# A change to a kernel

A Trainium2 kernel in raw Bass. Each change is traced through the code before it is run; then its result is given, and at the end why.

## The inputs

From the reference program:

~~~python
kernel_name = 'mk_macaron_d1_jaxref_r8_b209a5'
~~~

The reference program's inputs, by name, type and shape:

~~~text
L0_attn_hidden_states: float32 [4, 256, 256]
L0_attn_Wq: float32 [256, 256]
L0_attn_Wk: float32 [256, 256]
L0_attn_Wv: float32 [256, 256]
L0_attn_Wo: float32 [256, 256]
L0_attn_learnable_bias: float32 [32, 128]
L0_attn_softmax_offset: float32 [32]
L0_ffn_gate_w: float32 [64, 256]
L0_ffn_w_gate: float32 [64, 256, 176]
L0_ffn_w_up: float32 [64, 256, 176]
L0_ffn_w_down: float32 [64, 176, 256]
L0_ffn_sw_gate: float32 [256, 352]
L0_ffn_sw_up: float32 [256, 352]
L0_ffn_sw_down: float32 [352, 256]
~~~

## The kernel

This version passes the check below. Parts that the changes do not touch are left out, as marked.

~~~python
from contextlib import ExitStack
import numpy as np
import concourse.bass as bass
from concourse import mybir
F32 = mybir.dt.float32
BF16 = mybir.dt.bfloat16
U32 = mybir.dt.uint32
ALU = mybir.AluOpType
ACT = mybir.ActivationFunctionType
AX_X = mybir.AxisListType.X
P = 128
B, S, DM = 4, 256, 256
T = B * S
NT = T // P
KC = DM // P
NH, HD = 32, 8
MAXB = 128
E, TOPK, I = 64, 6, 176
CAP = 32
IS = 2 * I
EC = P // CAP
NC = E // EC
KEPT = 4
RING = 6
AHEAD = 3
ILO, IHI = P, I - P
SCRATCH = NT * CAP * E // 2
EPS = 1e-5
PAD = 3.0e38
MASKED = -1.0e30
FAR = 100000.0
NF = 4
RW = NF * EC + 3
NQUAD = T // S * NH // 4
SH = [P, P, IS - 2 * P]
class Chunk:
    def __init__(self, i, scale, c):
        self.i, self.scale, self.c = i, scale, c
    def times(self, k, plus=0):
        return self.i * (self.scale * k) + k * (self.c + plus)
    def rounds(self, of, k, plus=0):
        return self.i * (self.scale // of * k) + k * (self.c // of + plus)
    def after(self, k):
        return Chunk(self.i, self.scale, self.c + k)
    def below(self, k):
        return isinstance(self.i, int) and self.c < k
def wait_count(eng, sem, value):
    if isinstance(value, int) and value <= 0:
        return
    eng.wait_ge(sem, value)
# ... lines 51 to 67 left out
def norm_scalar(act, m, s):
    act.wait_ge(s.var_ready, 1)
    act.activation(m.std[:, :], m.var_eps[:, :], ACT.Sqrt).then_inc(s.std_ready, 1)
    for half in range(2):
        act.wait_ge(s.xnT_psum, 2 * half + 1)
        act.copy(m.xnT[:, 0, half * 512:half * 512 + 512], m.bank[2 * half][:, :]).then_inc(s.xnT_act, 1)
def norm_tensor(pe, m, s):
    for half in range(2):
        for q in range(4):
            t = 4 * half + q
            pe.wait_ge(s.xn_ready, t + 1)
            for c in range(KC):
                ins = pe.transpose(m.bank[2 * half + c][:, q * P:q * P + P],
                                   m.xn[:, t, c * P:c * P + P], m.ident[:, :])
                if q == 3:
                    ins.then_inc(s.xnT_psum, 1)
def norm_tile_moments(vec, m, s, t):
    vec.bn_stats(m.stats[:, t, :], m.x[:, t, :]).then_inc(s.stats_done, 1)
    vec.wait_ge(s.stats_done, t + 1)
    vec.bn_aggr(m.moments[:, t, :], m.stats[:, t, :]).then_inc(s.moments_done, 1)
    vec.wait_ge(s.moments_done, t + 1)
    vec.tensor_scalar(m.var_eps[:, t:t + 1], m.moments[:, t, 1:2], EPS, None, ALU.add).then_inc(s.var_ready, 1)
def norm_tile_scale(vec, m, s, t):
    vec.wait_ge(s.std_ready, t + 1)
    vec.reciprocal(m.rstd[:, t:t + 1], m.std[:, t:t + 1]).then_inc(s.rstd_ready, 1)
    vec.wait_ge(s.rstd_ready, t + 1)
    vec.scalar_tensor_tensor(out=m.shift[:, t:t + 1], in0=m.moments[:, t, 0:1], scalar=-1.0, in1=m.rstd[:, t:t + 1],
                             op0=ALU.mult, op1=ALU.mult).then_inc(s.shift_ready, 1)
def norm_tiles_scalar(act, m, s):
    def rows(t):
        act.wait_ge(s.shift_ready, t + 1)
        act.activation(m.xn[:, t, :], m.x[:, t, :], ACT.Identity, bias=m.shift[:, t:t + 1],
                       scale=m.rstd[:, t:t + 1]).then_inc(s.xn_ready, 1)
    def copies(half):
        for c in range(KC):
            act.wait_ge(s.xnT_psum, 2 * half + c + 1)
            act.copy(m.xnT[:, c, half * 512:half * 512 + 512], m.bank[2 * half + c][:, :])\
               .then_inc(s.xnT_act, 1)
    for t in range(NT):
        act.wait_ge(s.var_ready, t + 1)
        act.activation(m.std[:, t:t + 1], m.var_eps[:, t:t + 1], ACT.Sqrt).then_inc(s.std_ready, 1)
        if t > 0:
            rows(t - 1)
        if t == 5:
            copies(0)
    rows(NT - 1)
    copies(1)
class NormSems:
    def __init__(self, sem):
        self.stats_done = sem("stats_done")
        self.moments_done = sem("moments_done")
        self.var_ready = sem("var_ready")
        self.std_ready = sem("std_ready")
        self.rstd_ready = sem("rstd_ready")
        self.shift_ready = sem("shift_ready")
        self.xn_ready = sem("xn_ready")
        self.xnT_psum = sem("xnT_psum")
        self.xnT_vec = sem("xnT_vec")
        self.xnT_act = sem("xnT_act")
def load_expert_chunk(sp, w, slot, loaded, n):
    chunk = slice(n, n + 1)
    sp.dma_start(slot.gu, w.w_gu[chunk].squeeze(0)).then_inc(loaded, 16)
    sp.dma_start(slot.lo, w.w_lo[chunk].squeeze(0)).then_inc(loaded, 16)
    sp.dma_start(slot.hi, w.w_hi[chunk].squeeze(0)).then_inc(loaded, 16)
def first_chunks(sp, w, m, loaded):
    for n in range(KEPT):
        load_expert_chunk(sp, w, m.slots[n], loaded[n], n)
def zero_table(eng, w, m, tiles, table_zeroed):
    table_tiles = w.table.rearrange("(t p k) d -> t p k d", p=P, k=TOPK)
    for t in tiles:
        eng.dma_start(table_tiles[t], m.zeros[:, :].unsqueeze(1).to_broadcast([P, TOPK, DM]))\
           .then_inc(table_zeroed, 16)
def feed_forward(nc, w, m, sems, tag, weights_loaded, gathered, scattered, table_zeroed, first,
                 attention_loaded):
    last = not first
    with ExitStack() as ctx:
        def sb(name, shape, dt=F32):
            return ctx.enter_context(nc.sbuf_tensor(f"{tag}_{name}", shape, dt))
        def sem(name):
            return sems(name)
        flat_onehot = m.scratch[:, :]
        onehot = flat_onehot.bitcast(BF16).rearrange("p (t c e) -> p t c e", t=NT, c=CAP)
        width, down_width = EC * KC * 2 * I, EC * DM
        slots = m.slots + [
            WeightSlot(sb("w_gu4", [P, width]), sb("w_lo4", [ILO, down_width]), sb("w_hi4", [IHI, down_width])),
            WeightSlot(flat_onehot[:, 0:width], flat_onehot[:, width:width + down_width],
                       flat_onehot[0:IHI, width + down_width:width + 2 * down_width])]
# ... lines 155 to 181 left out
        h = sb("h", [P, 2, I])
        hT = sb("hT", [P, 2, 2 * P])
        y = sb("y", [P, 2, DM])
        total = y
        s = NormSems(sem)
        after = NormSems(lambda name: sem(f"after_{name}")) if first else None
        (x_loaded, small_loaded, consts_ready, zeros_ready, pads_ready, xn_stored, logits_psum,
         logits_sb, top_ready, replaced_ready, chosen_ready, shifted_ready, expl_ready, esum_ready, rsum_ready,
         probs_ready, weight_ready, scan_ready, counts_psum, unchosen_ready, place_ready, onehot_ready, fact_ready,
         rest_ready, slots_psum, slot_sums_ready, own_ready, slot_step, slots_ready, sh_up_psum, sh_silu_ready,
         sh_hT_ready, sh_y_psum, sh_added, xgT_psum, xgT_ready, gu_psum, silu_ready, h_ready, hT_psum, hT_ready,
         y_psum, y_ready, total_ready, x_ready, out_stored, mask_ready) = [sem(n) for n in (
             "x_loaded small_loaded consts_ready zeros_ready pads_ready xn_stored logits_psum "
             "logits_sb top_ready replaced_ready chosen_ready shifted_ready expl_ready esum_ready rsum_ready "
             "probs_ready weight_ready scan_ready counts_psum unchosen_ready place_ready onehot_ready fact_ready "
             "rest_ready slots_psum slot_sums_ready own_ready slot_step slots_ready sh_up_psum sh_silu_ready "
             "sh_hT_ready sh_y_psum sh_added xgT_psum xgT_ready gu_psum silu_ready h_ready hT_psum hT_ready "
             "y_psum y_ready total_ready x_ready out_stored mask_ready").split()]
        choices_loaded = [sem(f"choices_loaded{i}") for i in range(4)]
        bank = m.bank
        logits_bank = bank[4][:, :].rearrange("p (t e) -> p t e", e=E)
# ... lines 203 to 214 left out
        def _(sp):
            if first:
                for t in range(NT):
                    sp.dma_start(m.x[:, t, :], x_tiles[t]).then_inc(x_loaded, 16)
                sp.dma_start(m.gate[:, :, :], w.gate_t.rearrange("(c p) e -> p c e", p=P)).then_inc(small_loaded, 16)
                sp.dma_start(m.sh_gate[:, :, :], w.sw_gate.rearrange("(c p) i -> p c i", p=P)).then_inc(small_loaded, 16)
                sp.dma_start(m.sh_up[:, :, :], w.sw_up.rearrange("(c p) i -> p c i", p=P)).then_inc(small_loaded, 16)
                sp.dma_start(m.sh_down[:, 0:2, :],
                             w.sw_down[0:2 * P, :].rearrange("(c p) d -> p c d", p=P)).then_inc(small_loaded, 16)
                sp.dma_start(m.sh_down[0:SH[2], 2, :], w.sw_down[2 * P:IS, :]).then_inc(small_loaded, 16)
                first_chunks(sp, w, m, weights_loaded)
            else:
                load_expert_chunk(sp, w, slots[4], weights_loaded[4], 4)
            for t in range(NT):
                if first:
                    sp.wait_ge(s.xn_ready, t + 1)
                sp.dma_start(xn_tiles[t], m.xn[:, t, :]).then_inc(xn_stored, 16)
            if first:
                sp.wait_ge(gathered[AHEAD - 1], 16)
                zero_table(sp, w, m, range(NT // 2, NT), table_zeroed)
                load_expert_chunk(sp, w, slots[4], weights_loaded[4], 4)
            sp.wait_ge(slots_psum, 1)
            if first:
                w_qkv, w_o = attention_weights(m)
                sp.dma_start(w_qkv, w.w_qkv.rearrange("(c p) n -> p c n", p=P)).then_inc(attention_loaded, 16)
                sp.dma_start(w_o, w.w_o.rearrange("(c p) n -> p c n", p=P)).then_inc(attention_loaded, 16)
            load_expert_chunk(sp, w, slots[5], weights_loaded[5], 5)
            for n in range(RING, NC):
                sp.wait_ge(weights_loaded[n % RING], 48 * (n // RING))
                sp.wait_ge(y_psum, n + 1 - RING)
                load_expert_chunk(sp, w, slots[n % RING], weights_loaded[n % RING], n)
            for p in range(2):
                sp.wait_ge(scattered[p], 16 * (NC // 2))
            for t in range(NT):
                if t >= 4:
                    sp.wait_ge(total_ready, t - 3)
                sp.dma_start(choice_rows[t % 4], table_tiles[t].rearrange("p k d -> p (k d)"))\
                  .then_inc(choices_loaded[t % 4], 16)
            if last:
                for t in range(NT):
                    sp.wait_ge(x_ready, t + 1)
                    sp.dma_start(out_tiles[t], m.x[:, t, :]).then_inc(out_stored, 16)
                sp.wait_ge(out_stored, 16 * NT)
        @block.gpsimd
        def _(pool):
            if first:
                pool.memset(m.ident[:, :], 0.0).then_inc(zeros_ready, 1)
                pool.memset(m.triangle[:, :], 1.0).then_inc(zeros_ready, 1)
                pool.memset(m.resets[:, :, :], 1.0).then_inc(zeros_ready, 1)
                pool.memset(m.zeros[:, :], 0.0).then_inc(zeros_ready, 1)
                pool.wait_ge(zeros_ready, 4)
                pool.affine_select(out=m.ident[:, :], in_=m.ident[:, :], compare_op=ALU.not_equal, fill=1.0,
                                   base=0, pattern=[[-1, P]], channel_multiplier=1).then_inc(consts_ready, 1)
                pool.affine_select(out=m.triangle[:, :], in_=m.triangle[:, :], compare_op=ALU.is_gt, fill=0.0,
                                   base=0, pattern=[[1, P]], channel_multiplier=-1).then_inc(consts_ready, 1)
                pool.memset(m.ones[:, :], 1.0).then_inc(consts_ready, 1)
                pool.memset(m.resets[:, :, 0:1], 0.0).then_inc(consts_ready, 1)
                pool.wait_ge(consts_ready, 1)
                pool.tensor_copy(m.by_expert[:, :].rearrange("p (e c) -> p e c", e=EC),
                                 m.ident[:, :].rearrange("p (c e) -> p e c", e=EC)).then_inc(consts_ready, 1)
            token = facts[:, :, :, NF * EC:]
            pool.iota(token[:, :, :, 0], pattern=[[0, NT], [0, NC]], base=0, channel_multiplier=1,
                      allow_small_or_imprecise_dtypes=True).then_inc(rest_ready, 1)
            pool.iota(token[:, :, :, 1], pattern=[[P, NT], [0, NC]], base=0, channel_multiplier=0,
                      allow_small_or_imprecise_dtypes=True).then_inc(rest_ready, 1)
            pool.memset(token[:, :, :, 2], 1.0).then_inc(rest_ready, 1)
            weight = expl[:, :, :].rearrange("p t (e n) -> p t n e", n=NC)
            pool.wait_ge(scan_ready, 1)
            pool.tensor_tensor(facts[:, :, :, 0:EC], rank[:, :].rearrange("p (t e n) -> p t n e", n=NC, e=EC),
                              chosen[:, :, :].rearrange("p t (e n) -> p t n e", n=NC),
                              ALU.subtract).then_inc(fact_ready, 1)
            for part in range(1, NF):
                pool.wait_ge(probs_ready, 2 * part - 1 if part > 1 else 1)
                f = facts[:, :, :, part * EC:(part + 1) * EC]
                pool.tensor_copy(f, weight).then_inc(fact_ready, 1)
                if part < NF - 1:
                    pool.wait_ge(fact_ready, part + 1)
                    pool.tensor_tensor(weight, weight, f, ALU.subtract).then_inc(probs_ready, 2)
            pool.wait_ge(xn_stored, 16 * NT)
            pool.wait_ge(slots_ready, 2)
            def gather(n):
                if n >= AHEAD:
                    pool.wait_ge(xgT_psum, n + 1 - AHEAD)
                pool.indirect_dma_start(
                    out=xg[n % AHEAD], out_offset=None, in_=xn_rows,
                    in_offset=bass.IndirectOffsetOnAxis(ap=gather_index[:, n:n + 1], axis=0),
                    bounds_check=T - 1, oob_is_err=False).then_inc(gathered[n % AHEAD], 16)
            for n in range(AHEAD):
                gather(n)
            for n in range(NC):
                if n + AHEAD < NC:
                    gather(n + AHEAD)
                pool.wait_ge(y_ready, n + 1)
                if n == 0:
                    pool.wait_ge(table_zeroed, 16 * NT)
                pool.indirect_dma_start(
                    out=w.table, out_offset=bass.IndirectOffsetOnAxis(ap=scatter_index[:, n:n + 1], axis=0),
                    in_=y[:, n % 2, :], in_offset=None,
                    bounds_check=T * TOPK - 1, oob_is_err=False).then_inc(scattered[n % 2], 16)
        @block.scalar
        def _(act):
            if first:
                norm_scalar(act, m, s)
                act.wait_ge(zeros_ready, 4)
                zero_table(act, w, m, range(NT // 2), table_zeroed)
            act.wait_ge(logits_psum, 1)
            act.copy(logits[:, :, 0:E], logits_bank).then_inc(logits_sb, 1)
            act.wait_ge(shifted_ready, 1)
            act.activation(expl[:, :, :], shifted[:, :, :], ACT.Exp).then_inc(expl_ready, 1)
            def shared_silu(k):
                act.wait_ge(sh_up_psum, k + 1)
                if k >= 2:
                    act.wait_ge(sh_hT_ready, k - 1)
                rows = SH[k % 3]
                act.activation(sh_silu[0:rows, k % 2, :], sh_up_banks[k][0][0:rows, :], ACT.Silu)\
                   .then_inc(sh_silu_ready, 1)
            for k in range(3):
                shared_silu(k)
            def gate(n):
                par = n.c % 2
                act.wait_ge(gu_psum, n.times(1, 1))
                wait_count(act, h_ready, n.times(1, -1))
                act.activation(gsilu[:, par, :], gu_banks[par][:, 0:I], ACT.Silu).then_inc(silu_ready, 1)
            def weigh(n):
                par = n.c % 2
                act.wait_ge(y_psum, n.times(1, 1))
                wait_count(act, scattered[par], n.rounds(2, 16))
                act.activation(y[:, par, :], y_banks[par][:, 0:DM], ACT.Copy,
                               scale=slot_weight[:, bass.ds(n.times(1), 1)]).then_inc(y_ready, 1)
            def step(n):
                gate(n)
                if not n.below(1):
                    weigh(n.after(-1))
            for c in range(3):
                step(Chunk(0, 2, c))
                shared_silu(3 + c)
            with act.Fori(0, (NC - 4) // 2) as i:
                for c in (3, 4):
                    step(Chunk(i, 2, c))
            step(Chunk(0, 2, NC - 1))
            weigh(Chunk(0, 2, NC - 1))
            if first:
                norm_tiles_scalar(act, m, after)
        @block.vector
        def _(vec):
            vec.memset(logits[:, :, E:E + 2], PAD).then_inc(pads_ready, 1)
            if first:
                vec.memset(m.own_mask[:, :], 0.0).then_inc(mask_ready, 1)
                vec.wait_ge(mask_ready, 1)
                for e in range(EC):
                    vec.memset(m.own_mask[e * CAP:(e + 1) * CAP, e:e + 1], 1.0).then_inc(mask_ready, 1)
                vec.wait_ge(mask_ready, 1 + EC)
                vec.wait_ge(x_loaded, 16 * NT)
                norm_vector(vec, m, s)
# ... lines 369 to 443 left out
            def take_rows(n):
                par = n.c % 2
                vec.wait_ge(xgT_psum, n.times(1, 1))
                wait_count(vec, gu_psum, n.times(1, -1))
                vec.tensor_copy(xgT[:, par, :], rows_banks[par][:, 0:KC * P]).then_inc(xgT_ready, 1)
# ... lines 449 to 460 left out
            def step(n):
                multiply(n)
                if n.below(NC - 1) or not isinstance(n.i, int):
                    take_rows(n.after(1))
                take_hidden(n)
# ... lines 466 to 492 left out
        def _(pe):
# ... lines 494 to 514 left out
            def shared_down(half):
                pe.wait_ge(sh_hT_ready, 3 * half + 3)
                for t in range(4):
                    to = sh_y_banks[half][t // 2][:, t % 2 * DM:t % 2 * DM + DM]
                    for part in range(3):
                        ins = pe.matmul(to, sh_hT[0:SH[part], part, t * P:t * P + P],
                                        m.sh_down[0:SH[part], part, :], start=(part == 0), stop=(part == 2))
                ins.then_inc(sh_y_psum, 1)
# ... lines 523 to 572 left out
            def down(n):
                par, slot = n.c % 2, n.c % RING
                pe.wait_ge(hT_ready, n.times(2, 1))
                wait_count(pe, y_ready, n.times(1, -1))
                for e in range(EC):
                    rows = slice(e * CAP, (e + 1) * CAP)
                    wide = slice(e * DM, (e + 1) * DM)
                    pe.matmul(y_banks[par][rows, 0:DM], hT[:, par, e * CAP:(e + 1) * CAP], slots[slot].lo[:, wide],
                              start=True, stop=False)
                    ins = pe.matmul(y_banks[par][rows, 0:DM], hT[0:IHI, par, P + e * CAP:P + (e + 1) * CAP],
                                    slots[slot].hi[:, wide], start=False, stop=True)
                ins.then_inc(y_psum, 1)
            def step(n):
                up(n)
                if not n.below(1):
                    down(n.after(-1))
                if n.below(NC - 1) or not isinstance(n.i, int):
                    rows_in(n.after(1))
                hidden(n)
            rows_in(Chunk(0, RING, 0))
            for c in range(3):
                step(Chunk(0, RING, c))
                if c == 0:
                    pe.wait_ge(slot_sums_ready, 2)
                    pe.wait_ge(sh_added, 2)
                shared_up(3 + c)
            with pe.Fori(0, (NC - 4) // RING) as i:
# ... lines 600 to 602 left out
            down(Chunk(0, RING, NC - 1))
            shared_down(1)
            if first:
                norm_tensor(pe, m, after)
def attention_weights(m):
    at = SCRATCH - KC * 4 * DM
    return (m.scratch[:, at:at + KC * 3 * DM].rearrange("p (c n) -> p c n", c=KC),
            m.scratch[:, at + KC * 3 * DM:].rearrange("p (c n) -> p c n", c=KC))
def attention(nc, w, m, used, next_weights_loaded, next_table_zeroed, attention_loaded):
    with ExitStack() as ctx:
        def sb(name, shape, dt=F32):
            return ctx.enter_context(nc.sbuf_tensor(f"at_{name}", shape, dt))
        def sem(name):
            return ctx.enter_context(nc.semaphore(f"at_{name}"))
        w_qkv, w_o = attention_weights(m)
        rope_cos = sb("rope_cos", [P, 2, 2, HD])
        rope_sin = sb("rope_sin", [P, 2, 2, HD])
        qk = m.scratch[:, 0:NT * 2 * DM].rearrange("p (t q n) -> p t q n", t=NT, q=2)
        v = sb("v", [P, NT, NH, HD + 1])
        bias_rows = sb("bias_rows", [NH, MAXB + S])
        bias = sb("bias", [P, 2, 8, S])
        offset = sb("offset", [P, NH])
        neg_offset = sb("neg_offset", [P, NH])
# ... lines 626 to 639 left out
        heads_out = sb("heads_out", [P, 2, 2, 4 * HD])
        attn, attnT = m.xn, m.xnT
        s = NormSems(sem)
        (small_loaded, rows_masked, rows_loaded, rows_stored, pad_ready, neg_off_ready,
         ones_ready, qkv_psum, cos_done, sin_done, qk_ready, v_ready, staged, v_staged, qkT_psum, qkT_ready,
         s_psum, scored, exp_done, pT_psum, pT_vec, pT_act, pv_psum, outT_ready, turned_psum, off_in, off_ready,
         den_ready, rden_ready,
         quad_out, attn_stored, attnT_psum, attnT_vec, attnT_act, o_psum, x_ready) = [sem(n) for n in (
             "small_loaded rows_masked rows_loaded rows_stored pad_ready neg_off_ready "
             "ones_ready qkv_psum cos_done sin_done qk_ready v_ready staged v_staged qkT_psum qkT_ready "
             "s_psum scored exp_done pT_psum pT_vec pT_act pv_psum outT_ready turned_psum off_in off_ready "
             "den_ready rden_ready "
             "quad_out attn_stored attnT_psum attnT_vec attnT_act o_psum x_ready").split()]
        bias_loaded = [sem(f"bias_loaded{i}") for i in range(2)]
        bank = m.bank
# ... lines 655 to 659 left out
        def _(sp):
            sp.dma_start(rope_cos[:, :, :, :].rearrange("p t q c -> p (t q c)"), w.rope_cos).then_inc(small_loaded, 16)
            sp.dma_start(rope_sin[:, :, :, :].rearrange("p t q c -> p (t q c)"), w.rope_sin).then_inc(small_loaded, 16)
            sp.dma_start(offset[:, :], w.offset.partition_broadcast(P)).then_inc(small_loaded, 16)
            sp.wait_ge(rows_masked, 2)
            sp.dma_start(bias_rows[:, P:2 * P], w.bias_reversed).then_inc(rows_loaded, 16)
            sp.wait_ge(rows_loaded, 16)
            sp.dma_start(w.bias_dram.rearrange("p h r -> h p r"),
                         bias_rows[:, :].unsqueeze(1).to_broadcast([NH, P, 3 * P])).then_inc(rows_stored, 16)
            sp.wait_ge(rows_stored, 16)
            for o in range(NH // 8):
                wait_count(sp, scored, (o - 1) * B * 8 * 2)
                skewed = bass.AP(w.bias_dram.tensor, o * 8 * 3 * P + P - 1, [[NH * 3 * P - 1, P], [3 * P, 8], [1, S]])
                sp.dma_start(bias[:, o % 2, :, :], skewed).then_inc(bias_loaded[o % 2], 16)
                if o == 1:
                    first_chunks(sp, w, m, next_weights_loaded)
                    zero_table(sp, w, m, range(NT), next_table_zeroed)
        @block.gpsimd
        def _(pool):
            pool.sem_clear(range(min(used), max(used) + 1))
            pool.memset(bias_rows[:, 0:P], 0.0).then_inc(rows_masked, 1)
            pool.memset(bias_rows[:, 2 * P:3 * P], MASKED).then_inc(rows_masked, 1)
            pool.memset(qk_pad[:, :, :, :, :, :], 0.0).then_inc(pad_ready, 1)
            pool.memset(v_quad[:, :, :, :, :], 0.0).then_inc(pad_ready, 1)
            pool.memset(v[:, :, :, HD:HD + 1], 1.0).then_inc(ones_ready, 1)
            pool.memset(heads_out[:, :, :, :], 0.0).then_inc(attn_stored, 1)
            for t in range(NT):
                pool.wait_ge(cos_done, t + 1)
                pool.wait_ge(sin_done, 2 * t + 2)
                pool.tensor_tensor(qk[:, t, :, :].rearrange("p q n -> p (q n)"), by_cos[:, t % 2, :],
                                   by_sin[:, t % 2, :], ALU.add).then_inc(qk_ready, 1)
            pool.wait_ge(qk_ready, NT)
            pool.wait_ge(v_ready, NT)
            pool.wait_ge(pad_ready, 2)
            pool.wait_ge(ones_ready, 1)
            def stage_heads(o, j):
                wait_count(pool, qkT_psum, o * 8 + (j - 1))
                for tile in range(2):
                    src = qk[:, bass.ds(j // 2 * 2 + tile, 1), :, bass.ds(o * 64 + j % 2 * 32, 32)]\
                        .rearrange("p a q (g d) -> p (a q) g d", g=4)
                    pool.tensor_copy(qk_pad[:, j % 2, tile, :, :, 0:HD], src).then_inc(staged, 1)
            def stage_values(o, j):
                wait_count(pool, pv_psum, o * 8 + (j - 1))
                src = v[:, j // 2 * 2:j // 2 * 2 + 2, bass.ds(o * 8 + j % 2 * 4, 4), :]
                pool.tensor_copy(v_quad[:, j % 2, :, :, 0:HD + 1], src).then_inc(v_staged, 1)
            def store(o, j):
                pool.wait_ge(quad_out, o * 8 + (j + 1))
                pool.tensor_copy(attn[:, j // 2 * 2:j // 2 * 2 + 2, bass.ds(o * 64 + j % 2 * 32, 32)],
                                 heads_out[:, j % 2, :, :]).then_inc(attn_stored, 1)
            def behind(step, o, j, lag):
                if j >= lag:
                    step(o, j - lag)
                elif not isinstance(o, int):
                    step(o - 1, j - lag + 8)
            def octet(o):
                for j in range(2 * B):
                    stage_heads(o, j)
                    behind(stage_values, o, j, 2)
                    behind(store, o, j, 4)
            octet(0)
            with pool.Fori(1, NH // 8) as o:
                octet(o)
            for j in (6, 7):
                stage_values(NH // 8 - 1, j)
            for j in range(4, 8):
                store(NH // 8 - 1, j)
# ... lines 726 to 736 left out
        def exists(number):
            return not isinstance(number, int) or number >= 0
        def last_round(i):
            return isinstance(i, int) and i == NQUAD // 2 - 1
        @block.scalar
        def _(act):
            for t in range(NT):
                act.wait_ge(qkv_psum, t + 1)
                act.copy(v[:, t, :, 0:HD], bank[6 + t % 2][:, 0:DM].rearrange("p (h d) -> p h d", d=HD))\
                   .then_inc(v_ready, 1)
            def take_qkT(quad, q2):
                act.wait_ge(qkT_psum, quad + 1)
                wait_count(act, s_psum, quad * 2 - 2)
                act.copy(qkT[:, q2, :, :, :].rearrange("p t q n -> p (t q n)"), qk_bank[:, :])\
                   .then_inc(qkT_ready, 1)
            def take_off(quad, q2):
                act.wait_ge(off_in, quad + 1)
                act.activation(off_exp[:, q2, :, :], off_shift[:, q2, :, :], ACT.Exp).then_inc(off_ready, 1)
            def take_outT(quad, q2):
                act.wait_ge(pv_psum, quad + 1)
                wait_count(act, turned_psum, quad - 1)
                act.copy(heads_outT[:, q2, :], outT_sums).then_inc(outT_ready, 1)
            def take_probsT(i, p):
                wait_count(act, pv_psum, i * 2 + (p // 2 - 1))
                act.wait_ge(pT_psum, i * 8 + (2 * p + 2))
                act.copy(probsT[:, (2 * p + 1) % 8, :], probs_banks[1][:, 0:P + S]).then_inc(pT_act, 1)
            def pair(i, p, o):
                n = i * 4 + p
                if p == 0 or p == 2 and not last_round(i):
                    take_qkT(i * 2 + (p // 2 + 1), 1 - p // 2)
                wait_count(act, pT_psum, n * 2 - 6)
                for k in (2 * p, 2 * p + 1):
                    act.wait_ge(scored, i * 16 + (2 * k + 2))
                    act.activation(probs[:, k, 0:P], neg_scores[:, k % 4, 0:P], ACT.Exp,
                                   bias=neg_max[:, k, 0:1], scale=-1.0).then_inc(exp_done, 1)
                    act.activation(probs[:, k, P:P + S], neg_scores[:, k % 4, P:P + S], ACT.Exp,
                                   bias=neg_max[:, k, 1:2], scale=-1.0).then_inc(exp_done, 1)
                if exists(n - 2):
                    take_probsT(i, p - 2)
                if p % 2 == 0:
                    if exists(i * 2 + (p // 2 - 2)):
                        take_outT(i * 2 + (p // 2 - 2), p // 2)
                    if exists(i * 2 + (p // 2 - 1)):
                        take_off(i * 2 + (p // 2 - 1), 1 - p // 2)
            take_qkT(0, 0)
            by_pairs(act, pair)
            take_probsT(NQUAD // 2, -2)
            take_outT(NQUAD - 2, 0)
            take_off(NQUAD - 1, 1)
            take_probsT(NQUAD // 2, -1)
            take_outT(NQUAD - 1, 1)
            for half in range(2):
                act.wait_ge(attnT_psum, 2 * half + 1)
                act.copy(attnT[:, 0, half * 512:half * 512 + 512], bank[2 * half][:, :]).then_inc(attnT_act, 1)
            norm_tiles_scalar(act, m, s)
        @block.vector
        def _(vec):
            vec.wait_ge(small_loaded, 16 * 3)
            vec.tensor_scalar(neg_offset[:, :], offset[:, :], -1.0, None, ALU.mult).then_inc(neg_off_ready, 1)
            for t in range(NT):
                vec.wait_ge(qkv_psum, t + 1)
                if t >= 2:
                    vec.wait_ge(qk_ready, t - 1)
                src = bank[4 + t % 2][:, :].rearrange("p (q h d) -> p q h d", q=2, d=HD)
                cos = rope_cos[:, t % 2, :, :].unsqueeze(2)
                sin = rope_sin[:, t % 2, :, :].unsqueeze(2)
                to_cos = by_cos[:, t % 2, :].rearrange("p (q h d) -> p q h d", q=2, d=HD)
                to_sin = by_sin[:, t % 2, :].rearrange("p (q h d) -> p q h d", q=2, d=HD)
                half = HD // 2
                vec.tensor_tensor(to_sin[:, :, :, 0:half], src[:, :, :, half:HD],
                                  sin[:, :, :, 0:half].to_broadcast([P, 2, NH, half]), ALU.mult).then_inc(sin_done, 1)
                vec.tensor_tensor(to_sin[:, :, :, half:HD], src[:, :, :, 0:half],
                                  sin[:, :, :, half:HD].to_broadcast([P, 2, NH, half]), ALU.mult).then_inc(sin_done, 1)
                vec.tensor_tensor(to_cos, src, cos.to_broadcast([P, 2, NH, HD]), ALU.mult).then_inc(cos_done, 1)
            def take_probsT(i, p):
                n = i * 4 + p
                wait_count(vec, pv_psum, i * 2 + (p // 2 - 1))
                vec.wait_ge(pT_psum, n * 2 + 1)
                vec.tensor_copy(probsT[:, 2 * p % 8, :], probs_banks[0][:, 0:P + S]).then_inc(pT_vec, 1)
# ... lines 816 to 866 left out
            for t in range(NT):
                vec.wait_ge(o_psum, t + 1)
                vec.tensor_tensor(m.x[:, t, :], bank[4 + t % 2][:, 0:DM], m.x[:, t, :], ALU.add).then_inc(x_ready, 1)
                vec.wait_ge(x_ready, t + 1)
                norm_tile_moments(vec, m, s, t)
                if t > 0:
                    norm_tile_scale(vec, m, s, t - 1)
            norm_tile_scale(vec, m, s, NT - 1)
        @block.tensor
        def _(pe):
            pe.wait_ge(attention_loaded, 16 * 2)
            for t in range(NT):
                if t >= 2:
                    pe.wait_ge(cos_done, t - 1)
                    pe.wait_ge(v_ready, t - 1)
                rows = slice(t * P, t * P + P)
                for c in range(KC):
                    pe.matmul(bank[4 + t % 2][:, :], m.xnT[:, c, rows], w_qkv[:, c, 0:2 * DM],
                              start=(c == 0), stop=(c == KC - 1))
                for c in range(KC):
                    ins = pe.matmul(bank[6 + t % 2][:, 0:DM], m.xnT[:, c, rows], w_qkv[:, c, 2 * DM:3 * DM],
                                    start=(c == 0), stop=(c == KC - 1))
                ins.then_inc(qkv_psum, 1)
            pe.wait_ge(cos_done, NT)
            pe.wait_ge(v_ready, NT)
            def turn_heads(quad, q2):
                pe.wait_ge(staged, quad * 2 + 2)
                wait_count(pe, qkT_ready, quad)
                for tile in range(2):
                    for which in range(2):
                        at = (2 * tile + which) * P
                        ins = pe.transpose(qk_bank[:, at:at + P],
                                           qk_pad[:, q2, tile, which, :, :].rearrange("p g r -> p (g r)"),
                                           m.ident[:, :])
                ins.then_inc(qkT_psum, 1)
            def score(i, p):
                q2 = p // 2
# ... lines 904 to 979 left out
    def __init__(self, gu, lo, hi):
        self.gu, self.lo, self.hi = gu[:, :], lo[:, :], hi[:, :]
class OnChip:
    def __init__(self, sb, bank):
        self.bank = bank
        self.x = sb("x", [P, NT, DM])
        self.xn = sb("xn", [P, NT, DM])
        self.xnT = sb("xnT", [P, KC, T])
        self.stats = sb("stats", [P, NT, 6])
        self.moments = sb("moments", [P, NT, 2])
        self.var_eps = sb("var_eps", [P, NT])
        self.std = sb("std", [P, NT])
        self.rstd = sb("rstd", [P, NT])
        self.shift = sb("shift", [P, NT])
        self.gate = sb("gate", [P, KC, E])
        self.sh_gate = sb("sh_gate", [P, KC, IS])
        self.sh_up = sb("sh_up", [P, KC, IS])
        self.sh_down = sb("sh_down", [P, 3, DM])
        self.slots = [WeightSlot(sb(f"w_gu{i}", [P, EC * KC * 2 * I]), sb(f"w_lo{i}", [ILO, EC * DM]),
                                 sb(f"w_hi{i}", [IHI, EC * DM])) for i in range(KEPT)]
        self.scratch = sb("scratch", [P, SCRATCH])
        self.ident = sb("ident", [P, P])
        self.by_expert = sb("by_expert", [P, P])
        self.triangle = sb("triangle", [P, P], BF16)
        self.ones = sb("ones", [P, P], BF16)
        self.resets = sb("resets", [P, NT, E])
        self.own_mask = sb("own_mask", [P, EC])
        self.zeros = sb("zeros", [P, DM])
class Dram:
    def __init__(self, nc, given, out):
        self.x = given["x"]
        self.gate_t = given["gate_t"]
        self.w_gu, self.w_lo, self.w_hi = given["w_gu"], given["w_lo"], given["w_hi"]
        self.sw_gate, self.sw_up, self.sw_down = given["sw_gate"], given["sw_up"], given["sw_down"]
        self.w_qkv, self.w_o = given["w_qkv"], given["w_o"]
        self.bias_reversed, self.offset = given["bias_reversed"], given["offset"]
        self.rope_cos, self.rope_sin = given["rope_cos"], given["rope_sin"]
        self.out = out
        self.xn_dram = nc.dram_tensor("xn_rows", [T, DM], F32).ap()
        self.table = nc.dram_tensor("choice_table", [T * TOPK, DM], F32).ap()
        self.bias_dram = nc.dram_tensor("bias_rows_dram", [P, NH, 3 * P], F32).ap()
def build(nc, given, out):
    w = Dram(nc, given, out)
    with ExitStack() as ctx:
        def sb(name, shape, dt=F32):
            return ctx.enter_context(nc.sbuf_tensor(name, shape, dt))
        m = OnChip(sb, [ctx.enter_context(nc.psum_tensor(f"bank{i}", [P, 512], F32)) for i in range(8)])
        loaded = [[ctx.enter_context(nc.semaphore(f"ff{f}_weights{i}")) for i in range(RING)] for f in range(2)]
        gathered, scattered = ([[ctx.enter_context(nc.semaphore(f"ff{f}_{name}{i}")) for i in range(depth)]
                                for f in range(2)] for name, depth in (("gathered", AHEAD), ("scattered", 2)))
        table_zeroed = [ctx.enter_context(nc.semaphore(f"ff{f}_table_zeroed")) for f in range(2)]
        ff_sems = {}
        def ff_sem(name):
            if name not in ff_sems:
                ff_sems[name] = ctx.enter_context(nc.semaphore(f"ff_{name}"))
            return ff_sems[name]
        attention_loaded = ctx.enter_context(nc.semaphore("attention_loaded"))
        feed_forward(nc, w, m, ff_sem, "ff0", loaded[0], gathered[0], scattered[0], table_zeroed[0],
                     True, attention_loaded)
        attention(nc, w, m, [x.num for x in ff_sems.values()], loaded[1], table_zeroed[1], attention_loaded)
        feed_forward(nc, w, m, ff_sem, "ff1", loaded[1], gathered[1], scattered[1], table_zeroed[1],
                     False, attention_loaded)
def rope_tables():
    half = HD // 2
    freq = 1.0 / 10000.0 ** (np.arange(half, dtype=np.float32) / np.float32(half))
    angle = np.outer(np.arange(S, dtype=np.float32), freq.astype(np.float32)).astype(np.float32)
    cos = np.concatenate([np.cos(angle), np.cos(angle)], axis=1)
    sin = np.concatenate([-np.sin(angle), np.sin(angle)], axis=1)
    scale = np.array([HD ** -0.5, 1.0], dtype=np.float32)
    def lay(table):
        table = table.astype(np.float32).reshape(2, P, 1, HD) * scale.reshape(1, 1, 2, 1)
        return np.ascontiguousarray(table.transpose(1, 0, 2, 3).reshape(P, 4 * HD).astype(np.float32))
    return lay(cos), lay(sin)
def kernel(**inputs):
# ... lines 1054 to 1073 left out
    for name, value in laid.items():
        value = np.ascontiguousarray(value)
        arrays[f"in_{name}"] = value
        given[name] = nc.dram_tensor(f"in_{name}", value.shape, mybir.dt.from_np(value.dtype),
                                     kind="ExternalInput").ap()
    build(nc, given, nc.dram_tensor("out_x", [B, S, DM], F32, kind="ExternalOutput").ap())
# ... lines 1080 to 1082 left out
~~~

## The check

Each version is built for the chip and then run in the instruction-level simulator with its race detector on. The run must end, and the outputs must be finite and agree with the reference within bounds. A version can fail by a data race, a semaphore race, a deadlock, NaN or inf, wrong values, a read of memory that it has not written, or a refusal by the build. The simulator fills memory that was never written with NaN and refuses most reads of bytes that still belong to an earlier tile.

## Change 1, to the kernel above

~~~diff
--- before.py
+++ after.py
@@ -112,6 +112,52 @@
             copies(0)
     rows(NT - 1)
     copies(1)
+def raw_qk(m, t):
+    return m.slots[t // 4].gu[:, t % 4 * 2 * DM:(t % 4 + 1) * 2 * DM]
+def raw_v(m, t, tiles=1):
+    return m.slots[2].gu[:, t * DM:(t + tiles) * DM]
+def project_tiles_scalar(act, m, s, qkv_psum, qkv_copied):
+    def turn(t):
+        act.wait_ge(s.shift_ready, t + 1)
+        act.activation(m.xn[:, t, :], m.x[:, t, :], ACT.Identity, bias=m.shift[:, t:t + 1],
+                       scale=m.rstd[:, t:t + 1]).then_inc(s.xn_ready, 1)
+        act.wait_ge(s.xnT_psum, t + 1)
+        act.copy(m.xnT[:, :, t * P:t * P + P], m.bank[t % 2][:, 0:KC * P].rearrange("p (c n) -> p c n", c=KC))\
+           .then_inc(s.xnT_act, 1)
+    def take(t):
+        act.wait_ge(qkv_psum, t + 1)
+        act.copy(raw_qk(m, t), m.bank[2 + t % 2][:, :]).then_inc(qkv_copied, 1)
+        act.copy(raw_v(m, t), m.bank[4 + t % 2][:, 0:DM]).then_inc(qkv_copied, 1)
+    for t in range(NT):
+        act.wait_ge(s.var_ready, t + 1)
+        act.activation(m.std[:, t:t + 1], m.var_eps[:, t:t + 1], ACT.Sqrt).then_inc(s.std_ready, 1)
+        if t >= 1:
+            turn(t - 1)
+        if t >= 2:
+            take(t - 2)
+    turn(NT - 1)
+    take(NT - 2)
+    take(NT - 1)
+def project_tiles_tensor(pe, m, s, attention_loaded, sh_added, qkv_psum, qkv_copied):
+    w_qkv, _ = attention_weights(m)
+    pe.wait_ge(attention_loaded, 16 * 2)
+    pe.wait_ge(sh_added, 4)
+    for t in range(NT):
+        pe.wait_ge(s.xn_ready, t + 1)
+        for c in range(KC):
+            ins = pe.transpose(m.bank[t % 2][:, c * P:c * P + P], m.xn[:, t, c * P:c * P + P], m.ident[:, :])
+        ins.then_inc(s.xnT_psum, 1)
+        pe.wait_ge(s.xnT_act, t + 1)
+        if t >= 2:
+            pe.wait_ge(qkv_copied, 2 * (t - 1))
+        rows = slice(t * P, t * P + P)
+        for c in range(KC):
+            pe.matmul(m.bank[2 + t % 2][:, :], m.xnT[:, c, rows], w_qkv[:, c, 0:2 * DM],
+                      start=(c == 0), stop=(c == KC - 1))
+        for c in range(KC):
+            ins = pe.matmul(m.bank[4 + t % 2][:, 0:DM], m.xnT[:, c, rows], w_qkv[:, c, 2 * DM:3 * DM],
+                            start=(c == 0), stop=(c == KC - 1))
+        ins.then_inc(qkv_psum, 1)
 class NormSems:
     def __init__(self, sem):
         self.stats_done = sem("stats_done")
@@ -138,7 +184,7 @@
         eng.dma_start(table_tiles[t], m.zeros[:, :].unsqueeze(1).to_broadcast([P, TOPK, DM]))\
            .then_inc(table_zeroed, 16)
 def feed_forward(nc, w, m, sems, tag, weights_loaded, gathered, scattered, table_zeroed, first,
-                 attention_loaded):
+                 attention_loaded, bias_stored):
     last = not first
     with ExitStack() as ctx:
         def sb(name, shape, dt=F32):
@@ -182,6 +228,7 @@
         h = sb("h", [P, 2, I])
         hT = sb("hT", [P, 2, 2 * P])
         y = sb("y", [P, 2, DM])
+        bias_rows = sb("bias_rows", [NH, MAXB + S]) if first else None
         total = y
         s = NormSems(sem)
         after = NormSems(lambda name: sem(f"after_{name}")) if first else None
@@ -190,13 +237,15 @@
          probs_ready, weight_ready, scan_ready, counts_psum, unchosen_ready, place_ready, onehot_ready, fact_ready,
          rest_ready, slots_psum, slot_sums_ready, own_ready, slot_step, slots_ready, sh_up_psum, sh_silu_ready,
          sh_hT_ready, sh_y_psum, sh_added, xgT_psum, xgT_ready, gu_psum, silu_ready, h_ready, hT_psum, hT_ready,
-         y_psum, y_ready, total_ready, x_ready, out_stored, mask_ready) = [sem(n) for n in (
+         y_psum, y_ready, total_ready, x_ready, out_stored, mask_ready,
+         rows_masked, rows_loaded, qkv_psum, qkv_copied) = [sem(n) for n in (
              "x_loaded small_loaded consts_ready zeros_ready pads_ready xn_stored logits_psum "
              "logits_sb top_ready replaced_ready chosen_ready shifted_ready expl_ready esum_ready rsum_ready "
              "probs_ready weight_ready scan_ready counts_psum unchosen_ready place_ready onehot_ready fact_ready "
              "rest_ready slots_psum slot_sums_ready own_ready slot_step slots_ready sh_up_psum sh_silu_ready "
              "sh_hT_ready sh_y_psum sh_added xgT_psum xgT_ready gu_psum silu_ready h_ready hT_psum hT_ready "
-             "y_psum y_ready total_ready x_ready out_stored mask_ready").split()]
+             "y_psum y_ready total_ready x_ready out_stored mask_ready "
+             "rows_masked rows_loaded qkv_psum qkv_copied").split()]
         choices_loaded = [sem(f"choices_loaded{i}") for i in range(4)]
         bank = m.bank
         logits_bank = bank[4][:, :].rearrange("p (t e) -> p t e", e=E)
@@ -223,6 +272,8 @@
                              w.sw_down[0:2 * P, :].rearrange("(c p) d -> p c d", p=P)).then_inc(small_loaded, 16)
                 sp.dma_start(m.sh_down[0:SH[2], 2, :], w.sw_down[2 * P:IS, :]).then_inc(small_loaded, 16)
                 first_chunks(sp, w, m, weights_loaded)
+                sp.wait_ge(rows_masked, 2)
+                sp.dma_start(bias_rows[:, P:2 * P], w.bias_reversed).then_inc(rows_loaded, 16)
             else:
                 load_expert_chunk(sp, w, slots[4], weights_loaded[4], 4)
             for t in range(NT):
@@ -250,6 +301,13 @@
                     sp.wait_ge(total_ready, t - 3)
                 sp.dma_start(choice_rows[t % 4], table_tiles[t].rearrange("p k d -> p (k d)"))\
                   .then_inc(choices_loaded[t % 4], 16)
+                if first and t >= NT // 2:
+                    if t == NT // 2:
+                        sp.wait_ge(rows_loaded, 16)
+                    copies = w.bias_dram.rearrange("(n p) h r -> n h p r", n=NT)
+                    for part in (2 * t - NT, 2 * t + 1 - NT):
+                        sp.dma_start(copies[part], bias_rows[:, :].unsqueeze(1).to_broadcast([NH, P // NT, 3 * P]))\
+                          .then_inc(bias_stored, 16)
             if last:
                 for t in range(NT):
                     sp.wait_ge(x_ready, t + 1)
@@ -272,6 +330,8 @@
                 pool.wait_ge(consts_ready, 1)
                 pool.tensor_copy(m.by_expert[:, :].rearrange("p (e c) -> p e c", e=EC),
                                  m.ident[:, :].rearrange("p (c e) -> p e c", e=EC)).then_inc(consts_ready, 1)
+                pool.memset(bias_rows[:, 0:P], 0.0).then_inc(rows_masked, 1)
+                pool.memset(bias_rows[:, 2 * P:3 * P], MASKED).then_inc(rows_masked, 1)
             token = facts[:, :, :, NF * EC:]
             pool.iota(token[:, :, :, 0], pattern=[[0, NT], [0, NC]], base=0, channel_multiplier=1,
                       allow_small_or_imprecise_dtypes=True).then_inc(rest_ready, 1)
@@ -354,7 +414,7 @@
             step(Chunk(0, 2, NC - 1))
             weigh(Chunk(0, 2, NC - 1))
             if first:
-                norm_tiles_scalar(act, m, after)
+                project_tiles_scalar(act, m, after, qkv_psum, qkv_copied)
         @block.vector
         def _(vec):
             vec.memset(logits[:, :, E:E + 2], PAD).then_inc(pads_ready, 1)
@@ -603,23 +663,22 @@
             down(Chunk(0, RING, NC - 1))
             shared_down(1)
             if first:
-                norm_tensor(pe, m, after)
+                project_tiles_tensor(pe, m, after, attention_loaded, sh_added, qkv_psum, qkv_copied)
 def attention_weights(m):
     at = SCRATCH - KC * 4 * DM
     return (m.scratch[:, at:at + KC * 3 * DM].rearrange("p (c n) -> p c n", c=KC),
             m.scratch[:, at + KC * 3 * DM:].rearrange("p (c n) -> p c n", c=KC))
-def attention(nc, w, m, used, next_weights_loaded, next_table_zeroed, attention_loaded):
+def attention(nc, w, m, used, next_weights_loaded, next_table_zeroed, bias_stored):
     with ExitStack() as ctx:
         def sb(name, shape, dt=F32):
             return ctx.enter_context(nc.sbuf_tensor(f"at_{name}", shape, dt))
         def sem(name):
             return ctx.enter_context(nc.semaphore(f"at_{name}"))
-        w_qkv, w_o = attention_weights(m)
+        _, w_o = attention_weights(m)
         rope_cos = sb("rope_cos", [P, 2, 2, HD])
         rope_sin = sb("rope_sin", [P, 2, 2, HD])
         qk = m.scratch[:, 0:NT * 2 * DM].rearrange("p (t q n) -> p t q n", t=NT, q=2)
         v = sb("v", [P, NT, NH, HD + 1])
-        bias_rows = sb("bias_rows", [NH, MAXB + S])
         bias = sb("bias", [P, 2, 8, S])
         offset = sb("offset", [P, NH])
         neg_offset = sb("neg_offset", [P, NH])
@@ -640,13 +699,13 @@
         heads_out = sb("heads_out", [P, 2, 2, 4 * HD])
         attn, attnT = m.xn, m.xnT
         s = NormSems(sem)
-        (small_loaded, rows_masked, rows_loaded, rows_stored, pad_ready, neg_off_ready,
-         ones_ready, qkv_psum, cos_done, sin_done, qk_ready, v_ready, staged, v_staged, qkT_psum, qkT_ready,
+        (small_loaded, pad_ready, neg_off_ready,
+         ones_ready, cos_done, sin_done, qk_ready, v_ready, staged, v_staged, qkT_psum, qkT_ready,
          s_psum, scored, exp_done, pT_psum, pT_vec, pT_act, pv_psum, outT_ready, turned_psum, off_in, off_ready,
          den_ready, rden_ready,
          quad_out, attn_stored, attnT_psum, attnT_vec, attnT_act, o_psum, x_ready) = [sem(n) for n in (
-             "small_loaded rows_masked rows_loaded rows_stored pad_ready neg_off_ready "
-             "ones_ready qkv_psum cos_done sin_done qk_ready v_ready staged v_staged qkT_psum qkT_ready "
+             "small_loaded pad_ready neg_off_ready "
+             "ones_ready cos_done sin_done qk_ready v_ready staged v_staged qkT_psum qkT_ready "
              "s_psum scored exp_done pT_psum pT_vec pT_act pv_psum outT_ready turned_psum off_in off_ready "
              "den_ready rden_ready "
              "quad_out attn_stored attnT_psum attnT_vec attnT_act o_psum x_ready").split()]
@@ -661,24 +720,20 @@
             sp.dma_start(rope_cos[:, :, :, :].rearrange("p t q c -> p (t q c)"), w.rope_cos).then_inc(small_loaded, 16)
             sp.dma_start(rope_sin[:, :, :, :].rearrange("p t q c -> p (t q c)"), w.rope_sin).then_inc(small_loaded, 16)
             sp.dma_start(offset[:, :], w.offset.partition_broadcast(P)).then_inc(small_loaded, 16)
-            sp.wait_ge(rows_masked, 2)
-            sp.dma_start(bias_rows[:, P:2 * P], w.bias_reversed).then_inc(rows_loaded, 16)
-            sp.wait_ge(rows_loaded, 16)
-            sp.dma_start(w.bias_dram.rearrange("p h r -> h p r"),
-                         bias_rows[:, :].unsqueeze(1).to_broadcast([NH, P, 3 * P])).then_inc(rows_stored, 16)
-            sp.wait_ge(rows_stored, 16)
+            sp.wait_ge(bias_stored, 16 * NT)
             for o in range(NH // 8):
                 wait_count(sp, scored, (o - 1) * B * 8 * 2)
                 skewed = bass.AP(w.bias_dram.tensor, o * 8 * 3 * P + P - 1, [[NH * 3 * P - 1, P], [3 * P, 8], [1, S]])
                 sp.dma_start(bias[:, o % 2, :, :], skewed).then_inc(bias_loaded[o % 2], 16)
                 if o == 1:
+                    sp.wait_ge(cos_done, NT)
+                    sp.wait_ge(sin_done, 2 * NT)
+                    sp.wait_ge(v_ready, B)
                     first_chunks(sp, w, m, next_weights_loaded)
                     zero_table(sp, w, m, range(NT), next_table_zeroed)
         @block.gpsimd
         def _(pool):
             pool.sem_clear(range(min(used), max(used) + 1))
-            pool.memset(bias_rows[:, 0:P], 0.0).then_inc(rows_masked, 1)
-            pool.memset(bias_rows[:, 2 * P:3 * P], MASKED).then_inc(rows_masked, 1)
             pool.memset(qk_pad[:, :, :, :, :, :], 0.0).then_inc(pad_ready, 1)
             pool.memset(v_quad[:, :, :, :, :], 0.0).then_inc(pad_ready, 1)
             pool.memset(v[:, :, :, HD:HD + 1], 1.0).then_inc(ones_ready, 1)
@@ -689,7 +744,7 @@
                 pool.tensor_tensor(qk[:, t, :, :].rearrange("p q n -> p (q n)"), by_cos[:, t % 2, :],
                                    by_sin[:, t % 2, :], ALU.add).then_inc(qk_ready, 1)
             pool.wait_ge(qk_ready, NT)
-            pool.wait_ge(v_ready, NT)
+            pool.wait_ge(v_ready, B)
             pool.wait_ge(pad_ready, 2)
             pool.wait_ge(ones_ready, 1)
             def stage_heads(o, j):
@@ -740,10 +795,9 @@
             return isinstance(i, int) and i == NQUAD // 2 - 1
         @block.scalar
         def _(act):
-            for t in range(NT):
-                act.wait_ge(qkv_psum, t + 1)
-                act.copy(v[:, t, :, 0:HD], bank[6 + t % 2][:, 0:DM].rearrange("p (h d) -> p h d", d=HD))\
-                   .then_inc(v_ready, 1)
+            for b in range(B):
+                act.copy(v[:, 2 * b:2 * b + 2, :, 0:HD],
+                         raw_v(m, 2 * b, 2).rearrange("p (t h d) -> p t h d", t=2, d=HD)).then_inc(v_ready, 1)
             def take_qkT(quad, q2):
                 act.wait_ge(qkT_psum, quad + 1)
                 wait_count(act, s_psum, quad * 2 - 2)
@@ -794,10 +848,9 @@
             vec.wait_ge(small_loaded, 16 * 3)
             vec.tensor_scalar(neg_offset[:, :], offset[:, :], -1.0, None, ALU.mult).then_inc(neg_off_ready, 1)
             for t in range(NT):
-                vec.wait_ge(qkv_psum, t + 1)
                 if t >= 2:
                     vec.wait_ge(qk_ready, t - 1)
-                src = bank[4 + t % 2][:, :].rearrange("p (q h d) -> p q h d", q=2, d=HD)
+                src = raw_qk(m, t).rearrange("p (q h d) -> p q h d", q=2, d=HD)
                 cos = rope_cos[:, t % 2, :, :].unsqueeze(2)
                 sin = rope_sin[:, t % 2, :, :].unsqueeze(2)
                 to_cos = by_cos[:, t % 2, :].rearrange("p (q h d) -> p q h d", q=2, d=HD)
@@ -874,21 +927,6 @@
             norm_tile_scale(vec, m, s, NT - 1)
         @block.tensor
         def _(pe):
-            pe.wait_ge(attention_loaded, 16 * 2)
-            for t in range(NT):
-                if t >= 2:
-                    pe.wait_ge(cos_done, t - 1)
-                    pe.wait_ge(v_ready, t - 1)
-                rows = slice(t * P, t * P + P)
-                for c in range(KC):
-                    pe.matmul(bank[4 + t % 2][:, :], m.xnT[:, c, rows], w_qkv[:, c, 0:2 * DM],
-                              start=(c == 0), stop=(c == KC - 1))
-                for c in range(KC):
-                    ins = pe.matmul(bank[6 + t % 2][:, 0:DM], m.xnT[:, c, rows], w_qkv[:, c, 2 * DM:3 * DM],
-                                    start=(c == 0), stop=(c == KC - 1))
-                ins.then_inc(qkv_psum, 1)
-            pe.wait_ge(cos_done, NT)
-            pe.wait_ge(v_ready, NT)
             def turn_heads(quad, q2):
                 pe.wait_ge(staged, quad * 2 + 2)
                 wait_count(pe, qkT_ready, quad)
@@ -1034,11 +1072,12 @@
                 ff_sems[name] = ctx.enter_context(nc.semaphore(f"ff_{name}"))
             return ff_sems[name]
         attention_loaded = ctx.enter_context(nc.semaphore("attention_loaded"))
+        bias_stored = ctx.enter_context(nc.semaphore("bias_stored"))
         feed_forward(nc, w, m, ff_sem, "ff0", loaded[0], gathered[0], scattered[0], table_zeroed[0],
-                     True, attention_loaded)
-        attention(nc, w, m, [x.num for x in ff_sems.values()], loaded[1], table_zeroed[1], attention_loaded)
+                     True, attention_loaded, bias_stored)
+        attention(nc, w, m, [x.num for x in ff_sems.values()], loaded[1], table_zeroed[1], bias_stored)
         feed_forward(nc, w, m, ff_sem, "ff1", loaded[1], gathered[1], scattered[1], table_zeroed[1],
-                     False, attention_loaded)
+                     False, attention_loaded, bias_stored)
 def rope_tables():
     half = HD // 2
     freq = 1.0 / 10000.0 ** (np.arange(half, dtype=np.float32) / np.float32(half))
~~~

### Trace

1. The hunks in order.
   - `raw_qk` and `raw_v` are new views of `m.slots[0..2].gu`.
   - `project_tiles_scalar` and `project_tiles_tensor` are new. They use banks 0-5, `m.xn`, `m.xnT`, `qkv_psum` and `qkv_copied`.
   - `feed_forward` takes `bias_stored`, allocates `bias_rows` in ff0, and gains four semaphores.
   - SP loads `bias_rows[:, P:2 * P]` early, then issues eight stores to `bias_dram` among the choice loads.
   - Pool gains two memsets of `bias_rows`.
   - ACT and PE end ff0 with the projection.
   - `attention` loses `bias_rows`, four semaphores and the projection. SP waits `bias_stored`, and the next weights gain waits on `cos_done`, `sin_done` and `v_ready`.
   - `v_ready` now counts `B`. The vector engine reads `raw_qk`, and `build` adds one semaphore.

2. Shapes. One `gu` row has EC*KC*2*I = 4*2*352 = 2816 floats. `raw_qk` ends at 4*512 = 2048, and t = 0..7 uses slots 0 and 1. `raw_v(7)` ends at 8*256 = 2048 in slot 2. All are in bounds. The new ACT copy writes `v[:, 2b:2b+2, :, 0:8]`, shape [128,2,32,8], from 512 floats, so the counts match.

3. Does the projection handshake lock up?
   - t=0: PE waits `xn_ready` 1. ACT does std(0), std(1), then `turn(0)`, which needs `shift_ready` 1. The printed attention pattern gives that after std(0); ff0's own vector tail is left out. PE transposes into bank 0, ACT copies it, `xnT_act` reaches 1, and PE writes banks 2 and 4.
   - t=2: PE transposes, then waits `qkv_copied` 2. ACT at loop t=2 does std(2), `turn(1)`, `take(0)`, which gives 2. `turn(2)` comes at loop t=3 and needs from PE only `xnT_psum` 3 before its copy. No cycle.
   - t=7: PE's matmuls need `qkv_copied` 12, from `take(5)` at loop t=7, before `turn(7)`. `turn(7)` needs transposes 7, which follow matmuls 6, which need 10 from `take(4)` at loop t=6. It closes.

4. Are transpose banks reused too early? PE writes bank t%2 for t+2 only after it has waited `xnT_act` for t. Banks 2-5 are reused after `qkv_copied` 2*(t-1), which covers both copies of tile t-2. ScalarE is strict FIFO by the Trainium skill's PSUM page, so that count cannot skip an earlier copy. No ACT/PE bank conflict comes from the new loop itself.

5. Can older users of banks 0-5 still be reading? `xn_ready` follows the norm of the final x. That follows choice loads, which follow `scattered[p] >= 16 * (NC // 2)`, so all 16 `weigh` reads are finished. The shared-expert banks are read by the vector engine; PE waits `sh_added` 4. `shared_add` is left out, but PE waits `sh_added` 2 before the second half's `shared_up`, and there are two halves of two banks, so 4 fits as the final count.

6. Do ACT's writes into `slots[0..2].gu` meet weights in use? The loads to all slots precede their use by PE, and all chunks are scattered before totals. PE reads are therefore over. Could `choice_rows` alias these slots? Its definition is left out. Four rows of 6*256 floats take 6144, and `attention_weights` starts at 8192-2048 = 6144 of scratch, which suggests scratch. No printed line puts it in a `gu` slot.

7. `w_qkv` at 6144..7680 of scratch: slot 5 ends at 2816+2048 = 4864, and attention's `qk` ends at 4096. PE waits `attention_loaded` 32 before matmul 0, and that also covers `w_o` for attention on the same engine.

8. Who writes the raw values before attention reads them? ACT's `take(0..7)` fills all eight tiles in ff0. The vector reads begin in the next block, as the old PE read of `m.xnT` did after ACT wrote it. The cross-block dependence has the form already used between those engines.

9. Overwrite of the raw values. The next `first_chunks` writes slots 0-3. SP waits `cos_done` 8, `sin_done` 16 and `v_ready` 4: two sin ops and one cos op per tile, and four ACT copies with b=0..3. The sums match. SP issues bias loads 0 and 1 before those waits, and the rotation loop needs Pool's `qk_ready` but no bias. No deadlock.

10. Bias path. Pool memsets columns 0:128 and 256:384; SP waits `rows_masked` 2, though its own load covers only 128:256, and then waits `rows_loaded` 16 at t=4. The memsets are earlier in Pool's stream than anything blocked on SP, so the early SP wait closes. Stores: t=4 gives parts 0,1; t=5 gives 2,3; t=7 gives 6,7. With n=8 and P//NT=16, all 128 copies are written. Eight stores give 128 = `16 * NT`. The skewed read waits for that total, so it sees every row.

11. Semaphore clear. `bias_stored` is made in `build` outside `ff_sems`, and before the first `ff_sem` call, so it lies outside the cleared range. The four new ff names are inside; each returns to zero for ff1. `rows_loaded` was waited by SP in ff0. The last `qkv_copied` increments have no waiter but belong to ACT instructions before the block ends. Total semaphores: 75 ff names (51+20+4), 26 in `build`, and about 50 in attention, under the 256 on the core, of which some are reserved.

12. Lifetime of `bias_rows`. It is now local to ff0, yet its stores are waited for only in attention, on SP. Attention buffers may take those bytes. Pool's first memsets there (`heads_out`, `v_quad`, `qk_pad`, the ones in `v`) do not wait on `bias_stored`. Does something order them? No printed semaphore does. The Trainium skill's DMA page makes the full semaphore count the proof of landing, so a block end alone proves nothing about these reads.

13. How exposed is it? `bias_rows` follows `y`, late in ff0's local range, on partitions 0-31. Overlap with an early-written attention tensor depends on omitted allocations. The last stores issue after `total_ready` 4, and the totals, norms and projections of the later tiles follow. Each store moves 32*16*1536 = 786 KB, a few microseconds. The reads likely finish first, but no wait says so. Buffers written after `bias_loaded` are covered by SP's wait. This remains possible rather than certain.

14. Space. ff0 grows by 384*4 = 1536 bytes; attention shrinks by the same. The ff0 total cannot be formed because its allocations are partly left out, but persistent tensors plus slot 4 already take about 165 KiB of roughly 208, so a refusal cannot be excluded.

15. Operands. ACT reads PSUM as fp32 and SBUF; the vector engine's two SBUF inputs both start at partition 0; no Pool instruction touches PSUM. The `to_broadcast` DMA source repeats, which is allowed; its destination names each element once.

16. Weighing. The counts, banks and handshake close. The first-ranked possible fault is the freed `bias_rows` read by late stores (a data race), then space. The riskiest new access that does close is `first_chunks` over the raw slots, closed by `sp.wait_ge(sin_done, 2 * NT)` and its two neighbours. The forecast is a pass.

Verdict before the run: it passes the check (chance of passing: 70 in 100).

### Result

The version failed with a data race.

~~~text
RaceCondition: Single-core race (core 0)
WRITE(at_heads_out) without proper synchronization with prior op READ(ff0_bias_rows) that updates bias_stored to 128, but this WRITE only waited on bias_stored >= 96. The prior op is SDMA packets on HWDGE queue of SP (qSPDynamicHW) engines 0,1,2,3,4,5,6,7,8,9,10,11,12,13,14,15 (#91 on engine 0).
Prior Instruction I-181 :  SP DMACopy out=[dt.float32@bias_rows_dram_set+1376256:[[384, 32], [12288, 16], [1, 384]]] in=[dt.float32@ff0_bias_rows_set:[[384, 32], [0, 16], [1, 384]]] queue=qSPDynamicHW mode=Copy oob_is_err=True cce_op=AluOpType.bypass single_packet=False ant_dge_precooked=True  update:S[bias_stored]+=16
Current Instruction I-1607 :  PL Memset out=[dt.float32@at_heads_out_set:[[128, 128], [1, 128]]] mode=Const constant=0  update:S[at_attn_stored]++1
~~~

## Trying a fix

Step 12 found it: Pool's `heads_out` memset (I-1607) reuses `ff0_bias_rows`. I-181 is part 7 (1376256 = 112 * 12288), reaching 128; 96 covers only parts 0-5. SP must wait 128 before ff0 ends, protecting every engine's reuse, beyond Pool's.

~~~diff
--- before.py
+++ after.py
@@ -309,4 +309,6 @@
                         sp.dma_start(copies[part], bias_rows[:, :].unsqueeze(1).to_broadcast([NH, P // NT, 3 * P]))\
                           .then_inc(bias_stored, 16)
+            if first:
+                sp.wait_ge(bias_stored, 16 * NT)
             if last:
                 for t in range(NT):
~~~

All eight stores are issued before the wait, and 8 * 16 = 128, so it cannot lock up. The block end should carry it to every engine, as `sem_clear` and the vector's unguarded `raw_qk` reads already require. No space or semaphore is added. The remaining risk is a second fault in attention that this race hid, perhaps at the slots or left-out buffers; the printed waits there close, so a pass is likely. Chance of passing: 87 in 100.

The patched version passed the check.

The pass confirms that SP's wait before ff0 ends satisfies the check and fits the forecast's reading that the block end carries that order to the other engines; the patched version was not run on a chip. The patch cures the fault and keeps the change. It gives up the overlap of the last stores with attention's start, and leaves the same wait at attention's head redundant. The try's "must" is too strong: the buffer could also be allocated in `build`, outside both scopes, or each engine that first writes its bytes in attention could wait for `bias_stored` 128.

## Why change 1 failed

Step 12 and the try found the fault. The rule that decides it is from the Trainium skill's DMA page: a DMA's own semaphore shows that it is done only at the full count. Here that count is 128, and Pool's memset was ordered only after 96, with nothing else to order it after the last two stores. Before the change the buffer was local to attention, and its store was waited for through `rows_stored` in the same scope. A chip would not be harmed by this memset: `heads_out` covers `bias_rows[:, 0:P]`, which already holds 0.0, so a late store would copy the same zeros into `bias_dram`. Not run there.

The trace in hindsight. Step 12 named the right buffer and asked the right question. Step 13 then discounted it with "The reads likely finish first, but no wait says so". Time is not an order, and the check runs a race detector. Step 16 turned an open race into "The forecast is a pass".

The printed lines were enough to forecast a failure by data race as the likelier result. The exact overlap was not printed, but several early Pool memsets stood ready to meet it.

Step 12's "No printed semaphore does" holds of the printed waits, but only the last two stores were left without an order. The choice load for t=7 follows the first six on SP's queue, and within one ring a later packet's write comes after an earlier packet's read. Its completion count likely gave Pool the partial credit in the message, through the vector engine's left-out wait and the block end.

The other counts hold on recount: 75 ff semaphores, 26 in `build`, 786 KB per store, and about 165 KiB for the persistent tensors plus slot 4. Attention has 44 semaphores, not about 50, which changes nothing. The space doubt in step 14 did not come true: the failing version was built and reached the simulator, and the patched version adds no space.

To carry over. When a change issues DMAs from a scoped buffer and moves the completion wait into a later scope, check that every engine that first writes the reused bytes there has an order after those DMAs. An order after their full count serves, or, where they only read the buffer, one after the full count of a later DMA whose writes follow those reads on every ring they use. An expected finishing time is no substitute.
